# A change to a kernel

A Trainium2 kernel in raw Bass. Each change is traced through the code before it is run; then its result is given, and at the end why.

## The inputs

From the reference program:

~~~python
kernel_name = 'mk_adaln_ffn_d1_seqx_r4_9eb8d8'
~~~

The reference program's inputs, by name, type and shape:

~~~text
x: float32 [4, 512, 512]
itok_B_0_6: int32 [4]
L0_cond_W: float32 [512, 512]
L0_cond_A: float32 [8, 16, 512]
L0_cond_Bm: float32 [8, 512, 16]
L0_cond_scalings: float32 [8]
L0_ffn_amp_w: float32 [512, 512]
L0_ffn_amp_b: float32 [512]
L0_ffn_ph_w: float32 [512, 512]
L0_ffn_ph_b: float32 [512]
L0_ffn_ent_w: float32 [2, 512, 2048]
L0_ffn_ent_b: float32 [2, 2048]
L0_ffn_ent_pw: float32 [2, 2048, 512]
L0_ffn_ent_pb: float32 [2, 512]
L0_ffn_path_w: float32 [2, 2, 512, 512]
L0_ffn_path_b: float32 [2, 2, 512]
L0_ffn_phase: float32 [2, 2, 512]
L0_ffn_ln3_g: float32 [2, 512]
L0_ffn_ln3_b: float32 [2, 512]
L0_ffn_ln4_g: float32 [2, 512]
L0_ffn_ln4_b: float32 [2, 512]
~~~

## The kernel

This version passes the check below. Parts that the changes do not touch are left out, as marked.

~~~python
import concourse.bass as bass
from concourse import mybir
from contextlib import ExitStack
import math
F32 = mybir.dt.float32
F32R = mybir.dt.float32r
I32 = mybir.dt.int32
ACT = mybir.ActivationFunctionType
ALU = mybir.AluOpType
P = 128
D = 512
B = 4
T = 512
KT = D // P
NT = T // P
L = 2
F = 2048
FT = F // P
NADAPT, RANK = 8, 16
EPS = 1e-5
STAGES = 2 * L
RING = 4
PATH_LOAD = ((7, 9, 11, 13), (2, 5, 8, 11))
PATH_TILE = ((8, 11, 13, 15), (3, 6, 9, 12))
NSLICE = 8
AMP_B, PH_B = 0, KT
ENT_B = 2 * KT
# ... lines 28 to 31 left out
SCALE = LN4_B + L * KT
NCOLS = SCALE + 1
ROUND = 1.5 * 2 ** 23
TWO_PI = [6.28125, round((2 * math.pi - 6.28125) * 2 ** 20) / 2 ** 20]
TWO_PI.append(2 * math.pi - sum(TWO_PI))
PI_BELOW = 3.1415925
class Tally:
    def __init__(self, sem):
        self.sem, self.count, self.loop = sem, 0, 0
    def enter(self, loop):
        self.loop, self.start = loop, self.count
    def leave(self, iterations):
        self.loop, self.count = 0, self.start + iterations * (self.count - self.start)
    def inc(self, instruction, engine=None):
        self.count += 1
        instruction.then_inc(self.sem, 1)
        if engine is not None:
            engine.wait_ge(self.sem, self.loop + self.count)
def build(nc, xt, xr, wc, ap, bt, aa, idx, cols, phase, pathb, entpb, gb_rows, ent, path, out):
    ctx = ExitStack()
    with ctx:
        def sb(name, shape, dt=F32):
            return ctx.enter_context(nc.sbuf_tensor(name, shape, dt))
        def sem(name):
            return ctx.enter_context(nc.semaphore(name))
# ... lines 57 to 69 left out
        mb_h = sb("mb_h", [P, KT, 2 * D], F32R)
        mb_l = sb("mb_l", [P, KT, 2 * D], F32R)
        x_h = sb("x_h", [P, KT, T], F32R)
        x_l = sb("x_l", [P, KT, T], F32R)
# ... lines 74 to 79 left out
        amp = sb("amp", [P, KT, T])
# ... lines 81 to 101 left out
        bank = [ctx.enter_context(nc.psum_tensor(f"bank{i}", [P, 512], F32)) for i in range(8)]
# ... lines 103 to 112 left out
        gates = [amp[:, m, :] for m in range(KT)]
        res = raw[:, 0:2, :].rearrange("p a (b c) -> p (a b) c", b=2)
        lsum_first = tile
# ... lines 116 to 118 left out
        STACK = [slice(0, 3 * RANK), slice(64, 64 + 3 * RANK)]
# ... lines 120 to 178 left out
        q_stacked = sem("q_stacked")
        lsum_done = sem("lsum_done")
        lhi = sem("lhi")
        llo = sem("llo")
        xhi = sem("xhi")
        xlo = sem("xlo")
        s_act = sem("s_act")
        abs_done = sem("abs_done")
# ... lines 187 to 193 left out
        STEPS = []
        for l in range(L):
            for k in range(FT):
                if k in PATH_LOAD[l]:
                    STEPS.append(("P", l, PATH_LOAD[l].index(k)))
                STEPS.append(("E", l, k))
        at = {step: g for g, step in enumerate(STEPS)}
        def raw_value(g):
            return 16 * (g // RING + 1)
        def slice_columns(s):
            h, m = divmod(s, KT)
            return slice((1 - h) * D + m * P, (1 - h) * D + (m + 1) * P)
        def lora_tile(c):
            h, k = divmod(c - 1, KT)
            return k, slice((1 - h) * D, (2 - h) * D)
        def stack_rows(c):
            return STACK[(c - 1) // KT]
        def gain_col(st, k):
            if st == 0:
                return None
            base = LN3_G + (st // 2) * KT if st % 2 else LN4_G
            return col[:, base + k:base + k + 1]
        def shift_col(st, k):
            if st == 0:
                return None
            base = LN3_B + (st // 2) * KT if st % 2 else LN4_B
            return col[:, base + k:base + k + 1]
        PATH_U = [2 * l * KT for l in range(L)]
        ENT_U = [(2 * l + 1) * KT for l in range(L)]
        LO_FOLD = 3 * KT
        LORA_GROUPS = ((), (1, 2, 3), (4, 5, 6), (7, 8))
        X_FIRST = (9, 12)
        BIAS_ORDER = (0, 1, 3, 2)
        WARM = 11
        ITEMS = NSLICE
        def order(with_next):
            y = [("Y", st, i) for st in range(STAGES) for i in range(NT)]
            s = [("S", s, 0) for s in range(NSLICE)] if with_next else []
            return y[:12] + s + y[12:]
        LAG = 2
        SELECT_AT = 2
        LORA_AT = 5
        X_AT = (7, 8)
        def transposed(item):
            return item[0] == "Y" and item[1] < STAGES - 1
        block = ctx.enter_context(nc.Block())
        @block.sync
        def _(sp):
            for k in range(KT):
                sp.dma_start(amp[:, k, :], wc[k]).then_inc(w_in[k], 16)
                sp.dma_start(fold[:, k, 0:D], ap[k, :, 0:D]).then_inc(amp_in[k], 16)
                sp.dma_start(fold[:, k, D:2 * D], ap[k, :, D:2 * D]).then_inc(ph_in[k], 16)
            sp.dma_start(gb[0:4, 0, :], phase).then_inc(rows_in, 16)
            sp.dma_start(gb[0:4, 1, :], pathb).then_inc(rows_in, 16)
            sp.dma_start(col[:, :], cols).then_inc(small_in, 16)
            sp.dma_start(idx_i[:, :], idx.partition_broadcast(P)).then_inc(small_in, 16)
            sp.dma_start(b_raw, bt).then_inc(b_in, 16)
            sp.dma_start(a_raw, aa).then_inc(a_in, 16)
            for g, (kind, l, k) in enumerate(STEPS):
                if g == RING - 1:
                    sp.wait_ge(rows_done, L + 1)
                if g >= RING:
                    was, wl, wk = STEPS[g - RING]
                    if was == "E":
                        sp.wait_ge(acc_done, wl * FT + wk + 1)
                    else:
                        sp.wait_ge(scaled, wl * KT + wk + 1)
                sp.dma_start(raw_slot[g % RING], (ent if kind == "E" else path)[l, k]).then_inc(
                    raw_in[g % RING], 16)
                if g == 1:
# ... lines 264 to 266 left out
                if g == RING:
                    sp.wait_ge(lo_done, LO_FOLD)
                    sp.dma_start(amp[:, :, :], xt[0]).then_inc(x_in, 16)
            def batch(b, with_next):
                if with_next:
                    sp.wait_ge(hlo, b * KT + KT)
                    sp.dma_start(amp[:, :, :], xt[bass.ds(b + 1, 1)].rearrange(
                        "a p k t -> (a p) k t")).then_inc(x_in, 16)
                for i in range(NT):
# ... lines 276 to 284 left out
            sp.dma_start(gb[:, :, :], gb_rows.partition_broadcast(P)).then_inc(gb_in, 16)
            sp.wait_ge(acc_done, L * FT)
            sp.dma_start(res, xr[0]).then_inc(res_in, 16)
            with sp.Fori(0, B - 1) as b:
                batch(b, True)
            batch(B - 1, False)
            for i in range(NT):
                sp.wait_ge(stored[i], B * 16)
        @block.gpsimd
        def _(pool):
            own = Tally(pool_chain)
            own.inc(nc.gpsimd.memset(ident[:, :], 0.0), pool)
            nc.gpsimd.affine_select(out=ident[:, :], in_=ident[:, :], compare_op=ALU.not_equal, fill=1.0,
                                    base=0, pattern=[[-1, P]], channel_multiplier=1).then_inc(const_done, 1)
            nc.gpsimd.memset(bias[:, :, :], 0.0).then_inc(const_done, 1)
            nc.gpsimd.memset(half_pi[:, :], math.pi / 2).then_inc(const_done, 1)
            own.inc(nc.gpsimd.memset(minus_quarter[:, :], -0.25), pool)
            nc.gpsimd.iota(target_i[:, :], [[-1, RANK]], base=0, channel_multiplier=1).then_inc(const_done, 1)
            nc.gpsimd.memset(target[:, :], -1000.0).then_inc(const_done, 1)
            own.inc(nc.gpsimd.memset(minus_half[:, :], -0.5), pool)
            own.inc(nc.gpsimd.memset(eps_sum[:, :], D * EPS), pool)
            own.inc(nc.gpsimd.memset(newton_a[:, :], -0.5 * math.sqrt(D)), pool)
            own.inc(nc.gpsimd.memset(newton_b[:, :], 1.5 * math.sqrt(D)), pool)
            nc.gpsimd.memset(corr[:, :], 0.0).then_inc(out_done, NT)
            nc.gpsimd.memset(root[:, :], 0.0).then_inc(v_done, NT)
            for c in range(1, ITEMS + 1):
                k, q = lora_tile(c)
                pool.wait_ge(lhi, c)
                nc.gpsimd.tensor_tensor(mb_l[:, k, q], lsum_first[c % 2], mb_h[:, k, q].bitcast(F32),
                                        ALU.subtract).then_inc(llo, 1)
            for l in range(L):
                pool.wait_ge(mod_in, 2 * (l + 1))
                for k in range(KT):
                    u = PATH_U[l] + k
                    g = at["P", l, k]
                    slot = raw_slot[g % RING].rearrange("p (a b) -> p a b", a=2)
                    pool.wait_ge(raw_in[g % RING], raw_value(g))
                    own.inc(nc.gpsimd.tensor_tensor(slot, slot, mod[:, :, :], ALU.mult), pool)
                    if u >= 2:
                        pool.wait_ge(stage_done, u - 1)
                    elif u == 0:
                        pool.wait_ge(llo, ITEMS)
                    own.inc(nc.gpsimd.tensor_tensor(tile[u % 2], slot[:, 0, :], slot[:, 1, :], ALU.add), pool)
                    diagonal = tile[u % 2][:, k * P:(k + 1) * P]
                    nc.gpsimd.tensor_tensor(diagonal, diagonal, ident[:, :], ALU.add).then_inc(scaled, 1)
            pool.wait_ge(acc_done, L * FT)
            nc.gpsimd.memset(ones, 1.0).then_inc(ones_done, 1)
            def token_scale(b, st, i, tiles=2):
                n = st * NT + i
                c, one = slice(n, n + tiles), slice(0, tiles)
                pool.wait_ge(sq_done, b * 16 + n + tiles)
                own.inc(nc.gpsimd.tensor_tensor(var[:, c], sumsq[:, c], eps_sum[:, one], ALU.add), pool)
                own.inc(nc.gpsimd.tensor_tensor(root[:, c], var[:, c], minus_half[:, one], ALU.pow), pool)
                own.inc(nc.gpsimd.tensor_tensor(corr[:, c], root[:, c], root[:, c], ALU.mult), pool)
                own.inc(nc.gpsimd.tensor_tensor(corr[:, c], corr[:, c], var[:, c], ALU.mult), pool)
                own.inc(nc.gpsimd.tensor_tensor(corr[:, c], corr[:, c], newton_a[:, one], ALU.mult), pool)
                own.inc(nc.gpsimd.tensor_tensor(corr[:, c], corr[:, c], newton_b[:, one], ALU.add), pool)
                nc.gpsimd.tensor_tensor(rstd[:, c], root[:, c], corr[:, c], ALU.mult).then_inc(r_done, 1)
            pool.wait_ge(gb_in, 16)
            links = 6 * STAGES * NT // 2
            def batch(b, with_next):
                for st in range(STAGES):
                    token_scale(b, st, 0)
                    if with_next or st < STAGES - 1:
                        token_scale(b, st, 2)
                    else:
                        token_scale(b, st, 2, 1)
                        token_scale(b, st, 3, 1)
                    if st == 0:
                        pool.wait_ge(res_in, b * 16 + 16)
                        for i in range(NT):
                            nc.gpsimd.tensor_tensor(res[:, i, :], res[:, i, :], gb[:, 1, :],
                                                    ALU.add).then_inc(res_done, 1)
                if with_next:
                    for i in range(NT):
                        pool.wait_ge(gained, b * NT + i + 1)
                        nc.gpsimd.tensor_tensor(res[:, i, :], work[:, i, :], res[:, i, :],
                                                ALU.add).then_inc(out_done, 1)
            with pool.Fori(0, B - 1) as b:
                own.enter(b * links)
                batch(b, True)
# ... lines 366 to 368 left out
        def _(act):
            for k in range(KT):
                act.wait_ge(w_in[k], 16)
                nc.scalar.activation(x_h[:, k, :], amp[:, k, :], ACT.Copy).then_inc(hi_done, 1)
                for landed, c in ((amp_in[k], slice(0, D)), (ph_in[k], slice(D, 2 * D))):
                    act.wait_ge(landed, 16)
                    nc.scalar.activation(mb_h[:, k, c], fold[:, k, c], ACT.Copy).then_inc(hi_done, 1)
            act.wait_ge(b_in, 16)
            nc.scalar.activation(am_h[:, :], b_raw, ACT.Copy).then_inc(b_hi, 1)
            act.wait_ge(reduced, 1)
            nc.scalar.activation(work[0:4, 1, :], gb[0:4, 0, :], ACT.Sin).then_inc(trig, 1)
# ... lines 380 to 384 left out
            def ent_high(slot, e, source, landed):
                act.wait_ge(raw_in[source], landed)
                if e >= RING:
                    act.wait_ge(step_done, e - RING + 1)
                nc.scalar.activation(ring_h[slot], raw_slot[source].rearrange("p (a b) -> p a b", a=2),
                                     ACT.Copy).then_inc(hi_done, 1)
            def ent_split(l, k):
                g = at["E", l, k]
                ent_high(k % RING, l * FT + k, g % RING, raw_value(g))
            def stage_sum(u, source):
                nc.scalar.activation(tile[u % 2], source, ACT.Copy,
                                     accum_out=rowsum[:, u:u + 1]).then_inc(summed, 1)
            def stage_high(u, st, k):
                gain, mean = gain_col(st, k), negmean[:, u:u + 1]
                act.wait_ge(summed, u + 1)
                nc.scalar.activation(mean, rowsum[:, u:u + 1], ACT.Copy, scale=-1.0 / D).then_inc(mean_done, 1)
                act.wait_ge(mean_done, u + 1)
                nc.scalar.activation(tile[u % 2], tile[u % 2], ACT.Identity, bias=mean).then_inc(centred, 1)
                act.wait_ge(centred, u + 1)
                nc.scalar.activation(stage_h[:, st, k, :], tile[u % 2], ACT.Copy,
                                     scale=1.0 if gain is None else gain).then_inc(stage_hi, 1)
            def path_tile(l, k):
                act.wait_ge(scaled, l * KT + k + 1)
                stage_sum(PATH_U[l] + k, tile[k % 2])
                stage_high(PATH_U[l] + k, 2 * l + 1, k)
            def ent_sum(l, k):
                if k == 0:
                    act.wait_ge(step_done, (l + 1) * FT)
                act.wait_ge(stage_done, ENT_U[l] + k - 1)
                stage_sum(ENT_U[l] + k, bank[KT + k][:, :])
            def ent_tile_high(l, k):
                stage_high(ENT_U[l] + k, 2 * l, k)
            def stack_a(bb, source):
                act.wait_ge(a_mm, bb + 1)
                for rows in STACK:
                    nc.scalar.activation(a_stack[rows, :], source[STACK[0], :], ACT.Copy).then_inc(a_stacked, 1)
            def lora_high(bb, c, place):
                act.wait_ge(lsum_done, bb * ITEMS + c)
                k, q = lora_tile(c)
                nc.scalar.activation(mb_h[:, k, q], place[c % 2], ACT.Copy).then_inc(lhi, 1)
            def x_high(bb, half):
                act.wait_ge(x_in, bb * 16 + 16)
                nc.scalar.activation(x_h[:, 2 * half:2 * half + 2, :], amp[:, 2 * half:2 * half + 2, :],
                                     ACT.Copy).then_inc(xhi, 1)
            def gate(bb, s, place):
                m = s % KT
                act.wait_ge(s_mm, bb * NSLICE + s + 1)
                if s < KT:
                    nc.scalar.activation(place[m], bank[m][:, :], ACT.Tanh,
                                         bias=col[:, PH_B + m:PH_B + m + 1]).then_inc(s_act, 1)
                else:
                    nc.scalar.activation(place[m], bank[m][:, :], ACT.Sigmoid,
                                         bias=col[:, AMP_B + m:AMP_B + m + 1]).then_inc(s_act, 1)
            def turn_abs(bb, m, place):
                act.wait_ge(s_act, bb * NSLICE + m + 1)
                nc.scalar.activation(place[m], place[m], ACT.Abs,
                                     bias=minus_quarter[:, :]).then_inc(abs_done, 1)
            def turn_sin(bb, m, place):
                act.wait_ge(abs_done, bb * KT + m + 1)
                nc.scalar.activation(place[m], place[m], ACT.Sin, scale=-math.pi,
                                     bias=half_pi[:, :]).then_inc(sin_done, 1)
            def h_high(bb, m, place):
                act.wait_ge(h_done, bb * KT + m + 1)
                nc.scalar.activation(h_h[:, m, :], place[m], ACT.Copy).then_inc(hhi, 1)
            for k in range(RING):
                ent_split(0, k)
            for m in range(KT):
                act.wait_ge(m_mm, m + 1)
                nc.scalar.activation(fold[:, m, 0:D], bank[m][:, :], ACT.Copy).then_inc(m_act, 1)
            for h in range(2):
                act.wait_ge(q_mm, h + 1)
                nc.scalar.activation(q_h[:, h * D:(h + 1) * D], bank[h][:, :], ACT.Copy).then_inc(q_hi, 1)
            act.wait_ge(scaled_a, 1)
            nc.scalar.activation(am_h[:, :], a_raw, ACT.Copy).then_inc(a_split, 1)
            act.wait_ge(mod_mm, 1)
            for p in range(2):
                nc.scalar.activation(mod[:, p, :], bank[2 + p][:, :], ACT.Copy).then_inc(mod_in, 1)
            stack_a(0, bank[0])
            def ent_and_path(l, k):
                ent_split(l, k)
                if k in PATH_TILE[l]:
                    path_tile(l, PATH_TILE[l].index(k))
            for j in range(RING):
                for c in LORA_GROUPS[j]:
                    lora_high(0, c, lsum_first)
                ent_and_path(0, RING + j)
            for k in range(2 * RING, FT):
                ent_and_path(0, k)
                if k in X_FIRST:
                    x_high(0, X_FIRST.index(k))
            act.wait_ge(mod_mm, 2)
            for p in range(2):
                nc.scalar.activation(mod[:, p, :], bank[2 + p][:, :], ACT.Copy).then_inc(mod_in, 1)
            ent_split(1, 0)
            ent_sum(0, 0)
            ent_sum(0, 1)
            ent_tile_high(0, 0)
            gate(0, 0, gates)
            ent_tile_high(0, 1)
            ent_sum(0, 2)
            ent_split(1, 1)
            ent_tile_high(0, 2)
            gate(0, 1, gates)
            ent_sum(0, 3)
            ent_tile_high(0, 3)
            gate(0, 2, gates)
            ent_split(1, 2)
            gate(0, 3, gates)
            ent_and_path(1, 3)
            for k in range(RING, FT):
                ent_and_path(1, k)
                if k < 2 * RING:
                    turn_abs(0, k - RING, gates)
                elif k < 3 * RING:
                    turn_sin(0, k - 2 * RING, gates)
                elif k == 3 * RING:
                    nc.scalar.activation(unread[:, :], half_pi[:, :], ACT.Sigmoid)
            def bias_row_sum(n):
                st = BIAS_ORDER[n]
                act.wait_ge(bias_mm, n + 1)
                nc.scalar.activation(bias[:, st, :], bank[KT + st][:, :], ACT.Copy,
                                     accum_out=rowsum[:, 16 + st:17 + st]).then_inc(bias_sum, 1)
            ent_sum(1, 0)
# ... lines 508 to 512 left out
            ent_tile_high(1, 2)
            h_high(0, 0, gates)
            gate(0, KT + 1, turn)
            ent_sum(1, 3)
            ent_tile_high(1, 3)
            h_high(0, 1, gates)
            act.wait_ge(acc_done, L * FT)
            gate(0, KT + 2, turn)
            gate(0, KT + 3, turn)
            h_high(0, 2, gates)
            h_high(0, 3, gates)
            for n in range(STAGES):
                bias_row_sum(n)
            def z_high(b, st, i):
                t = st * NT + i
                act.wait_ge(t_mm, b * 12 + t + 1)
                nc.scalar.activation(z_h[:, :, i * P:(i + 1) * P],
                                     bank[4 + t % 2][:, :].rearrange("p (k t) -> p k t", k=KT),
                                     ACT.Copy).then_inc(zhi, 1)
            def square(b, st, i):
                n = st * NT + i
                if n:
                    act.wait_ge(sq_done, b * 16 + n)
                act.wait_ge(v_done, b * 16 + n + 1 + NT)
                nc.scalar.activation(bank[7][:, :], work[:, i, :], ACT.Square,
                                     accum_out=sumsq[:, n:n + 1]).then_inc(sq_done, 1)
            def batch(b, with_next):
                seq = order(with_next)
                for pos, (kind, one, two) in enumerate(seq):
# ... lines 542 to 545 left out
                    else:
                        if one == 2:
                            act.wait_ge(llo, (b + 1) * ITEMS + ITEMS)
                        gate(b + 1, one, turn if one < KT else gates)
                        if 0 < one < KT:
# ... lines 551 to 570 left out
        def _(dve):
            own = Tally(dve_chain)
            ph, kk = gb[0:4, 0, :], work[0:4, 0, :]
            def fold_low(k):
                dve.wait_ge(hi_done, 3 * k + 1)
                nc.vector.tensor_tensor(x_l[:, k, :], amp[:, k, :], x_h[:, k, :].bitcast(F32),
                                        ALU.subtract).then_inc(lo_done, 1)
                for n, c in enumerate((slice(0, D), slice(D, 2 * D))):
                    dve.wait_ge(hi_done, 3 * k + n + 2)
                    nc.vector.tensor_tensor(mb_l[:, k, c], fold[:, k, c], mb_h[:, k, c].bitcast(F32),
                                            ALU.subtract).then_inc(lo_done, 1)
            for k in range(KT):
                fold_low(k)
            dve.wait_ge(b_hi, 1)
            nc.vector.tensor_tensor(am_l[:, :], b_raw, am_h[:, :].bitcast(F32), ALU.subtract).then_inc(b_lo, 1)
            dve.wait_ge(rows_in, 32)
            own.inc(nc.vector.tensor_scalar(kk, ph, 1.0 / (2 * math.pi), ROUND, ALU.mult, ALU.add), dve)
# ... lines 588 to 609 left out
            def select_rows(bb):
                nc.vector.tensor_scalar(select[:, :], target[:, :], idx_f[:, bass.ds(bb, 1)], None,
                                        ALU.is_equal).then_inc(select_done, 1)
            def stack_q(bb, half, source):
                dve.wait_ge(q_sel_mm, 2 * bb + half + 1)
                nc.vector.tensor_copy(q_stack[STACK[half], :], source[STACK[0], :]).then_inc(q_stacked, 1)
            def ent_low(l, k):
                raw2 = raw_slot[at["E", l, k] % RING].rearrange("p (a b) -> p a b", a=2)
                slot, e = k % RING, l * FT + k
                dve.wait_ge(hi_done, LO_FOLD + e + 1)
                nc.vector.tensor_tensor(ring_l[slot], raw2, ring_h[slot].bitcast(F32),
                                        ALU.subtract).then_inc(lo_done, 1)
                if e == 0:
                    dve.wait_ge(entpb_in, 32)
                else:
                    dve.wait_ge(acc_done, e)
                nc.vector.scalar_tensor_tensor(bias[:, 2 * l, :], raw2[:, 1, :], col[:, ENT_B + e:ENT_B + e + 1],
                                               bias[:, 2 * l, :], ALU.mult, ALU.add).then_inc(acc_done, 1)
            def stage_tile(u, st, k):
                t = tile[u % 2]
                gain, shift = gain_col(st, k), shift_col(st, k)
                if shift is not None:
                    dve.wait_ge(centred, u + 1)
                    if st % 2 == 0:
                        dve.wait_ge(acc_done, (st // 2 + 1) * FT)
                    own.inc(nc.vector.scalar_tensor_tensor(bias[:, st, :], t, shift, bias[:, st, :],
                                                           ALU.mult, ALU.add), dve)
                dve.wait_ge(stage_hi, u + 1)
                high = stage_h[:, st, k, :].bitcast(F32)
                if gain is None:
                    low = nc.vector.tensor_tensor(stage_l[:, st, k, :], t, high, ALU.subtract)
                else:
                    low = nc.vector.scalar_tensor_tensor(stage_l[:, st, k, :], t, gain, high,
                                                         ALU.mult, ALU.subtract)
                low.then_inc(stage_done, 1)
            def ent_and_path(l, k):
                ent_low(l, k)
                if k in PATH_TILE[l]:
                    path = PATH_TILE[l].index(k)
                    stage_tile(PATH_U[l] + path, 2 * l + 1, path)
            def lora_sum(bb, c, place, source):
                k, q = lora_tile(c)
                if c > 2:
                    dve.wait_ge(llo, bb * ITEMS + c - 2)
                dve.wait_ge(l_mm, bb * NSLICE + c)
                nc.vector.tensor_tensor(place[c % 2], source, fold[:, k, q], ALU.add).then_inc(lsum_done, 1)
            def lora_low(bb, c, place):
                k, q = lora_tile(c)
                dve.wait_ge(lhi, bb * ITEMS + c)
                nc.vector.tensor_tensor(mb_l[:, k, q], place[c % 2], mb_h[:, k, q].bitcast(F32),
                                        ALU.subtract).then_inc(llo, 1)
            def x_low(bb, half):
                s = slice(2 * half, 2 * half + 2)
                dve.wait_ge(xhi, bb * 2 + half + 1)
                nc.vector.tensor_tensor(x_l[:, s, :], amp[:, s, :], x_h[:, s, :].bitcast(F32),
                                        ALU.subtract).then_inc(xlo, 1)
            for k in range(RING):
                ent_low(0, k)
            for m in range(KT):
                dve.wait_ge(m_mm, KT + m + 1)
                nc.vector.tensor_copy(fold[:, m, D:2 * D], bank[KT + m][:, :]).then_inc(m_dve, 1)
            select_rows(0)
            for h in range(2):
                dve.wait_ge(q_hi, h + 1)
                nc.vector.tensor_tensor(q_l[:, h * D:(h + 1) * D], bank[h][:, :],
                                        q_h[:, h * D:(h + 1) * D].bitcast(F32), ALU.subtract).then_inc(q_lo, 1)
            dve.wait_ge(a_split, 1)
            nc.vector.tensor_tensor(am_l[:, :], a_raw, am_h[:, :].bitcast(F32), ALU.subtract).then_inc(a_split, 1)
            dve.wait_ge(m_act, KT)
            for j in range(RING):
                if j == 0:
                    stack_q(0, 0, bank[1])
                    stack_q(0, 1, bank[2])
                for c in LORA_GROUPS[j]:
                    lora_sum(0, c, lsum_first, bank[(c + 2) % 4][:, :])
                ent_and_path(0, RING + j)
            def ent_tile(l, k):
                stage_tile(ENT_U[l] + k, 2 * l, k)
            def h_product(bb, m, place, gate):
                dve.wait_ge(sin_done, bb * KT + m + 1)
                dve.wait_ge(s_act, bb * NSLICE + KT + m + 1)
                nc.vector.scalar_tensor_tensor(place[m], place[m], math.sqrt(2), gate[m],
                                               ALU.mult, ALU.mult).then_inc(h_done, 1)
            def h_low(bb, m, place):
                dve.wait_ge(hhi, bb * KT + m + 1)
                nc.vector.tensor_tensor(h_l[:, m, :], place[m], h_h[:, m, :].bitcast(F32),
                                        ALU.subtract).then_inc(hlo, 1)
            for k in range(2 * RING, FT):
                ent_and_path(0, k)
                if k in X_FIRST:
                    x_low(0, X_FIRST.index(k))
            ent_low(1, 0)
            ent_tile(0, 0)
            ent_tile(0, 1)
            ent_low(1, 1)
            ent_tile(0, 2)
            ent_tile(0, 3)
            for k in range(2, FT):
                ent_and_path(1, k)
            ent_tile(1, 0)
            ent_tile(1, 1)
            h_product(0, 0, gates, turn)
            ent_tile(1, 2)
            h_low(0, 0, gates)
            h_product(0, 1, gates, turn)
            ent_tile(1, 3)
            h_low(0, 1, gates)
            h_product(0, 2, gates, turn)
            def bias_centre(n):
                st = BIAS_ORDER[n]
                c = slice(16 + st, 17 + st)
                dve.wait_ge(bias_sum, n + 1)
                own.inc(nc.vector.tensor_scalar(negmean[:, c], rowsum[:, c], -1.0 / D, None, ALU.mult), dve)
                nc.vector.tensor_scalar(bias[:, st, :], bias[:, st, :], negmean[:, c], None,
                                        ALU.add).then_inc(bias_done, 1)
            h_product(0, 3, gates, turn)
            h_low(0, 2, gates)
            h_low(0, 3, gates)
            for n in range(STAGES):
                bias_centre(n)
            dve.wait_ge(bias_done, STAGES)
            def stage_out(b, st, i):
                n = st * NT + i
                dve.wait_ge(y_mm, b * 16 + n + 1)
                if st == 0:
                    dve.wait_ge(out_done, b * NT + i + 1)
                    nc.vector.tensor_tensor(work[:, i, :], bank[i][:, :], bias[:, st, :],
                                            ALU.add).then_inc(v_done, 1)
                else:
                    dve.wait_ge(r_done, b * 8 + (n - NT) // 2 + 1)
                    nc.vector.scalar_tensor_tensor(work[:, i, :], bank[i][:, :], rstd[:, n - NT:n - NT + 1],
                                                   bias[:, st, :], ALU.mult, ALU.add).then_inc(v_done, 1)
            def z_low(b, st, i):
                t = st * NT + i
                dve.wait_ge(zhi, b * 12 + t + 1)
                nc.vector.tensor_tensor(z_l[:, :, i * P:(i + 1) * P],
                                        bank[4 + t % 2][:, :].rearrange("p (k t) -> p k t", k=KT),
                                        z_h[:, :, i * P:(i + 1) * P].bitcast(F32), ALU.subtract).then_inc(zlo, 1)
            def gain_out(b, i, alone=False):
                n = (STAGES - 1) * NT + i
                dve.wait_ge(r_done, b * 8 + n // 2 + 1 + (alone and i == NT - 1))
                nc.vector.scalar_tensor_tensor(work[:, i, :], work[:, i, :], rstd[:, n:n + 1], gb[:, 0, :],
                                               ALU.mult, ALU.mult).then_inc(gained, 1)
            def finish(b, i):
                dve.wait_ge(gained, b * NT + i + 1)
                dve.wait_ge(res_done, b * NT + i + 1)
                nc.vector.tensor_tensor(res[:, i, :], work[:, i, :], res[:, i, :], ALU.add).then_inc(out_done, 1)
# ... lines 757 to 797 left out
        def _(pe):
            def split_product(dst, parts):
                passes = [(a, b) for lh, ll, rh, rl in parts for a, b in ((lh, rh), (lh, rl), (ll, rh))]
                for n, (a, b) in enumerate(passes):
                    last = nc.tensor.matmul(dst, a, b, start=n == 0, stop=n == len(passes) - 1)
                return last
            def fold_step(slot_h, slot_l, rhs_h, rhs_l, first_bank, first, final, each=None, identity=False):
                for m in range(KT):
                    s = slice(m * P, (m + 1) * P)
                    if identity:
                        nc.tensor.matmul(bank[first_bank + m][:, s], ident[:, :], ident[:, :], start=False,
                                         stop=False)
                    passes = ((slot_h[:, s], rhs_h), (slot_h[:, s], rhs_l), (slot_l[:, s], rhs_h))
                    for n, (a, b) in enumerate(passes):
                        last = nc.tensor.matmul(bank[first_bank + m][:, :], a, b, start=first and n == 0,
                                                stop=final and n == 2)
                    if each is not None and final:
                        last.then_inc(each, 1)
                return last
            pe.wait_ge(const_done, 1)
            for n in range(WARM):
                nc.tensor.matmul(bank[0][:, 0:P], ident[:, :], ident[:, :], start=n == 0, stop=n == WARM - 1)
            for k in range(KT):
                for h in range(2):
                    c = slice(h * D, (h + 1) * D)
                    pe.wait_ge(lo_done, 3 * k + h + 2)
                    fold_step(x_h[:, k, :], x_l[:, k, :], mb_h[:, k, c], mb_l[:, k, c], h * KT,
                              k == 0, k == KT - 1, m_mm)
            pe.wait_ge(b_lo, 1)
            for h in range(2):
                pe.wait_ge(m_act, h + 1)
                c = slice(h * D, (h + 1) * D)
                split_product(bank[h][:, :], [
                    (am_h[:, k * P:(k + 1) * P], am_l[:, k * P:(k + 1) * P], mb_h[:, k, c], mb_l[:, k, c])
                    for k in range(KT)]).then_inc(q_mm, 1)
            def spread_mod(l, first_bank):
                for p in range(2):
                    row = 2 * l + p
                    last = nc.tensor.matmul(bank[first_bank + p][:, :], ident[0:4, row:row + 1].to_broadcast([4, P]),
                                            mod_rows, start=True, stop=True)
                last.then_inc(mod_mm, 1)
            def ent_step(l, j, value, first, final):
                pe.wait_ge(lo_done, LO_FOLD + value)
                fold_step(ring_h[j][:, 0, :], ring_l[j][:, 0, :], ring_h[j][:, 1, :], ring_l[j][:, 1, :],
                          KT, first, final, identity=final).then_inc(step_done, 1)
            def ent_rest(l):
                with pe.Fori(0, FT // RING - 2) as i:
                    for j in range(RING):
                        ent_step(l, j, l * FT + RING + j + 1 + i * RING, False, False)
            def ent_last(l):
                for j in range(RING):
                    ent_step(l, j, (l + 1) * FT - RING + j + 1, False, j == RING - 1)
            def select_a(bb, dst):
                pe.wait_ge(select_done, bb + 1)
                nc.tensor.matmul(dst[STACK[0], :], pick_a_high, am_h[:, :], start=True, stop=False)
                nc.tensor.matmul(dst[STACK[0], :], pick_a_low, am_l[:, :], start=False,
                                 stop=True).then_inc(a_mm, 1)
            def select_q(bb, half, dst):
                c = slice((1 - half) * D, (2 - half) * D)
                nc.tensor.matmul(dst[STACK[0], :], pick_q_high, q_h[:, c], start=True, stop=False)
                nc.tensor.matmul(dst[STACK[0], :], pick_q_low, q_l[:, c], start=False,
                                 stop=True).then_inc(q_sel_mm, 1)
            def lora_product(bb, c, dst):
                k, _ = lora_tile(c)
                rows = stack_rows(c)
                if c == 1:
                    pe.wait_ge(a_stacked, 2 * bb + 2)
                    pe.wait_ge(q_stacked, 2 * bb + 2)
                nc.tensor.matmul(dst, a_stack[rows, k * P:(k + 1) * P], q_stack[rows, :], start=True,
                                 stop=True).then_inc(l_mm, 1)
            pe.wait_ge(rows_done, 1)
            pe.wait_ge(m_act, KT)
            spread_mod(0, 2)
            pe.wait_ge(m_dve, KT)
            for j in range(RING):
                ent_step(0, j, j + 1, j == 0, False)
                if j == 0:
                    pe.wait_ge(a_split, 2)
                    pe.wait_ge(q_lo, 2)
                    select_a(0, bank[0])
                    select_q(0, 0, bank[1])
                    pe.wait_ge(mod_in, 2)
                    select_q(0, 1, bank[2])
                for c in LORA_GROUPS[j]:
                    if c > 4:
                        pe.wait_ge(lsum_done, c - 4)
                    lora_product(0, c, bank[(c + 2) % 4][:, :])
            ent_rest(0)
            pe.wait_ge(lsum_done, ITEMS)
            spread_mod(1, 2)
            ent_last(0)
            def slice_product(bb, s, dst):
                c = slice_columns(s)
                if s == 0:
                    pe.wait_ge(xlo, bb * 2 + 2)
                    pe.wait_ge(llo, bb * ITEMS + KT)
                if s == KT:
                    pe.wait_ge(llo, bb * ITEMS + ITEMS)
                split_product(dst, [(mb_h[:, k, c], mb_l[:, k, c], x_h[:, k, :], x_l[:, k, :])
                                    for k in range(KT)]).then_inc(s_mm, 1)
            for s in range(KT):
                if s == 2:
                    pe.wait_ge(mod_in, 4)
                slice_product(0, s, bank[s][:, :])
            pe.wait_ge(summed, ENT_U[0] + KT)
            for j in range(RING):
                ent_step(1, j, FT + j + 1, j == 0, False)
            ent_rest(1)
            ent_last(1)
            def spread_bias(n):
                st = BIAS_ORDER[n]
                pe.wait_ge(stage_done, STAGES * KT if st == 2 else ENT_U[1])
                nc.tensor.matmul(bank[KT + st][:, :], ones, bias[:, st, :], start=True,
                                 stop=True).then_inc(bias_mm, 1)
            for m in range(KT):
                pe.wait_ge(s_act, m + 1)
                slice_product(0, KT + m, bank[m][:, :])
# ... lines 915 to 918 left out
            def stage_product(b, st, i, with_next):
                n = st * NT + i
                s = slice(i * P, (i + 1) * P)
                if st == 0:
                    if i == 0:
                        pe.wait_ge(s_act, b * NSLICE + NSLICE)
                        pe.wait_ge(hlo, b * KT + KT)
                    src_h, src_l = h_h, h_l
                else:
                    pe.wait_ge(zlo, b * 12 + n - NT + 1)
                    src_h, src_l = z_h, z_l
# ... lines 930 to 934 left out
            def transpose_tile(b, st, i):
                t = st * NT + i
                pe.wait_ge(v_done, b * 16 + t + 1 + NT)
                if t >= 2:
                    pe.wait_ge(zlo, b * 12 + t - 1)
                for k in range(KT):
                    last = nc.tensor.transpose(bank[4 + t % 2][:, k * P:(k + 1) * P], work[:, i, k * P:(k + 1) * P],
                                               ident[:, :])
                last.then_inc(t_mm, 1)
            def batch(b, with_next):
                seq = order(with_next)
                for pos, (kind, one, two) in enumerate(seq):
# ... lines 947 to 965 left out
                    if with_next and LORA_AT <= pos < LORA_AT + NSLICE:
                        c = pos - LORA_AT + 1
                        if c > 1:
                            pe.wait_ge(lsum_done, (b + 1) * ITEMS + c - 1)
                        lora_product(b + 1, c, bank[6][:, :])
            with pe.Fori(0, B - 1) as b:
                batch(b, True)
            batch(B - 1, False)
def kernel(**inputs):
# ... lines 975 to 977 left out
    def a(name):
        return np.asarray(inputs[name])
    def columns(v, tiles):
        return v.reshape(-1, tiles, P).transpose(2, 0, 1).reshape(P, -1)
# ... lines 982 to 1005 left out
    for name, v in arrays.items():
        v = np.ascontiguousarray(v)
        sent["in_" + name] = v
        args.append(nc.dram_tensor("in_" + name, v.shape, mybir.dt.from_np(v.dtype), kind="ExternalInput").ap())
    out = nc.dram_tensor("out_0", (B, P, NT, D), F32, kind="ExternalOutput").ap()
# ... lines 1011 to 1014 left out
~~~

## The check

Each version is built for the chip and then run in the instruction-level simulator with its race detector on. The run must end, and the outputs must be finite and agree with the reference within bounds. A version can fail by a data race, a semaphore race, a deadlock, NaN or inf, wrong values, a read of memory that it has not written, or a refusal by the build. The simulator fills memory that was never written with NaN and refuses most reads of bytes that still belong to an earlier tile.

## Change 1, to the kernel above

~~~diff
--- before.py
+++ after.py
@@ -206,6 +206,8 @@
         def lora_tile(c):
             h, k = divmod(c - 1, KT)
             return k, slice((1 - h) * D, (2 - h) * D)
+        def first_bank(c):
+            return (c + 2) % 4 if c <= KT else (c - 1) % 2
         def stack_rows(c):
             return STACK[(c - 1) // KT]
         def gain_col(st, k):
@@ -221,8 +223,9 @@
         PATH_U = [2 * l * KT for l in range(L)]
         ENT_U = [(2 * l + 1) * KT for l in range(L)]
         LO_FOLD = 3 * KT
-        LORA_GROUPS = ((), (1, 2, 3), (4, 5, 6), (7, 8))
-        X_FIRST = (9, 12)
+        LORA_EARLY = {1: (1, 2), 2: (3, 4)}
+        LORA_LATE = {12: (5, 6), 13: (7, 8)}
+        X_FIRST = (8, 9, 10, 11)
         BIAS_ORDER = (0, 1, 3, 2)
         WARM = 11
         ITEMS = NSLICE
@@ -233,7 +236,7 @@
         LAG = 2
         SELECT_AT = 2
         LORA_AT = 5
-        X_AT = (7, 8)
+        X_AT = (1, 2, 3, 4)
         def transposed(item):
             return item[0] == "Y" and item[1] < STAGES - 1
         block = ctx.enter_context(nc.Block())
@@ -307,11 +310,6 @@
             own.inc(nc.gpsimd.memset(newton_b[:, :], 1.5 * math.sqrt(D)), pool)
             nc.gpsimd.memset(corr[:, :], 0.0).then_inc(out_done, NT)
             nc.gpsimd.memset(root[:, :], 0.0).then_inc(v_done, NT)
-            for c in range(1, ITEMS + 1):
-                k, q = lora_tile(c)
-                pool.wait_ge(lhi, c)
-                nc.gpsimd.tensor_tensor(mb_l[:, k, q], lsum_first[c % 2], mb_h[:, k, q].bitcast(F32),
-                                        ALU.subtract).then_inc(llo, 1)
             for l in range(L):
                 pool.wait_ge(mod_in, 2 * (l + 1))
                 for k in range(KT):
@@ -323,7 +321,7 @@
                     if u >= 2:
                         pool.wait_ge(stage_done, u - 1)
                     elif u == 0:
-                        pool.wait_ge(llo, ITEMS)
+                        pool.wait_ge(llo, KT)
                     own.inc(nc.gpsimd.tensor_tensor(tile[u % 2], slot[:, 0, :], slot[:, 1, :], ALU.add), pool)
                     diagonal = tile[u % 2][:, k * P:(k + 1) * P]
                     nc.gpsimd.tensor_tensor(diagonal, diagonal, ident[:, :], ALU.add).then_inc(scaled, 1)
@@ -422,10 +420,9 @@
                 act.wait_ge(lsum_done, bb * ITEMS + c)
                 k, q = lora_tile(c)
                 nc.scalar.activation(mb_h[:, k, q], place[c % 2], ACT.Copy).then_inc(lhi, 1)
-            def x_high(bb, half):
+            def x_high(bb, k):
                 act.wait_ge(x_in, bb * 16 + 16)
-                nc.scalar.activation(x_h[:, 2 * half:2 * half + 2, :], amp[:, 2 * half:2 * half + 2, :],
-                                     ACT.Copy).then_inc(xhi, 1)
+                nc.scalar.activation(x_h[:, k, :], amp[:, k, :], ACT.Copy).then_inc(xhi, 1)
             def gate(bb, s, place):
                 m = s % KT
                 act.wait_ge(s_mm, bb * NSLICE + s + 1)
@@ -465,10 +462,12 @@
                 if k in PATH_TILE[l]:
                     path_tile(l, PATH_TILE[l].index(k))
             for j in range(RING):
-                for c in LORA_GROUPS[j]:
+                for c in LORA_EARLY.get(j, ()):
                     lora_high(0, c, lsum_first)
                 ent_and_path(0, RING + j)
             for k in range(2 * RING, FT):
+                for c in LORA_LATE.get(k, ()):
+                    lora_high(0, c, gates)
                 ent_and_path(0, k)
                 if k in X_FIRST:
                     x_high(0, X_FIRST.index(k))
@@ -479,6 +478,7 @@
             ent_sum(0, 0)
             ent_sum(0, 1)
             ent_tile_high(0, 0)
+            act.wait_ge(llo, ITEMS)
             gate(0, 0, gates)
             ent_tile_high(0, 1)
             ent_sum(0, 2)
@@ -658,10 +658,9 @@
                 dve.wait_ge(lhi, bb * ITEMS + c)
                 nc.vector.tensor_tensor(mb_l[:, k, q], place[c % 2], mb_h[:, k, q].bitcast(F32),
                                         ALU.subtract).then_inc(llo, 1)
-            def x_low(bb, half):
-                s = slice(2 * half, 2 * half + 2)
-                dve.wait_ge(xhi, bb * 2 + half + 1)
-                nc.vector.tensor_tensor(x_l[:, s, :], amp[:, s, :], x_h[:, s, :].bitcast(F32),
+            def x_low(bb, k):
+                dve.wait_ge(xhi, bb * KT + k + 1)
+                nc.vector.tensor_tensor(x_l[:, k, :], amp[:, k, :], x_h[:, k, :].bitcast(F32),
                                         ALU.subtract).then_inc(xlo, 1)
             for k in range(RING):
                 ent_low(0, k)
@@ -680,8 +679,11 @@
                 if j == 0:
                     stack_q(0, 0, bank[1])
                     stack_q(0, 1, bank[2])
-                for c in LORA_GROUPS[j]:
-                    lora_sum(0, c, lsum_first, bank[(c + 2) % 4][:, :])
+                early = LORA_EARLY.get(j, ())
+                for c in early:
+                    lora_sum(0, c, lsum_first, bank[first_bank(c)][:, :])
+                for c in early:
+                    lora_low(0, c, lsum_first)
                 ent_and_path(0, RING + j)
             def ent_tile(l, k):
                 stage_tile(ENT_U[l] + k, 2 * l, k)
@@ -695,6 +697,13 @@
                 nc.vector.tensor_tensor(h_l[:, m, :], place[m], h_h[:, m, :].bitcast(F32),
                                         ALU.subtract).then_inc(hlo, 1)
             for k in range(2 * RING, FT):
+                late = LORA_LATE.get(k, ())
+                if 5 in late:
+                    dve.wait_ge(xlo, KT)
+                for c in late:
+                    lora_sum(0, c, gates, bank[first_bank(c)][:, :])
+                for c in late:
+                    lora_low(0, c, gates)
                 ent_and_path(0, k)
                 if k in X_FIRST:
                     x_low(0, X_FIRST.index(k))
@@ -847,6 +856,10 @@
             def ent_last(l):
                 for j in range(RING):
                     ent_step(l, j, (l + 1) * FT - RING + j + 1, False, j == RING - 1)
+                    for c in LORA_LATE.get(FT - RING + j, ()) if l == 0 else ():
+                        if c > 6:
+                            pe.wait_ge(lsum_done, c - 2)
+                        lora_product(0, c, bank[first_bank(c)][:, :])
             def select_a(bb, dst):
                 pe.wait_ge(select_done, bb + 1)
                 nc.tensor.matmul(dst[STACK[0], :], pick_a_high, am_h[:, :], start=True, stop=False)
@@ -878,24 +891,24 @@
                     select_q(0, 0, bank[1])
                     pe.wait_ge(mod_in, 2)
                     select_q(0, 1, bank[2])
-                for c in LORA_GROUPS[j]:
-                    if c > 4:
-                        pe.wait_ge(lsum_done, c - 4)
-                    lora_product(0, c, bank[(c + 2) % 4][:, :])
+                for c in LORA_EARLY.get(j, ()):
+                    lora_product(0, c, bank[first_bank(c)][:, :])
             ent_rest(0)
-            pe.wait_ge(lsum_done, ITEMS)
+            pe.wait_ge(lsum_done, KT)
             spread_mod(1, 2)
             ent_last(0)
             def slice_product(bb, s, dst):
                 c = slice_columns(s)
                 if s == 0:
-                    pe.wait_ge(xlo, bb * 2 + 2)
+                    pe.wait_ge(xlo, bb * KT + KT)
                     pe.wait_ge(llo, bb * ITEMS + KT)
                 if s == KT:
                     pe.wait_ge(llo, bb * ITEMS + ITEMS)
                 split_product(dst, [(mb_h[:, k, c], mb_l[:, k, c], x_h[:, k, :], x_l[:, k, :])
                                     for k in range(KT)]).then_inc(s_mm, 1)
             for s in range(KT):
+                if s == 0:
+                    pe.wait_ge(lsum_done, ITEMS)
                 if s == 2:
                     pe.wait_ge(mod_in, 4)
                 slice_product(0, s, bank[s][:, :])
~~~

### Trace

1. Hunks in order.
 - `first_bank(c)` is new: c=1..4 give banks 3,0,1,2; c=5..8 give 0,1,0,1.
 - `LORA_GROUPS` becomes `LORA_EARLY = {1: (1, 2), 2: (3, 4)}` and `LORA_LATE = {12: (5, 6), 13: (7, 8)}`; `X_FIRST` becomes (8, 9, 10, 11).
 - `X_AT` becomes four positions.
 - Pool loses its `lhi` waits, its `mb_l` subtracts and their `llo` increments; the `u == 0` wait becomes `llo >= 4`.
 - `x_high` and `x_low` work on one k each (`xhi`, `xlo`).
 - Act: early `lora_high` through `tile`, late through `gates` (`amp`); `gate(0, 0)` is preceded by `llo >= 8`.
 - DVE: early and late `lora_sum` plus `lora_low`, the late ones behind `xlo >= 4`.
 - PE: `ent_last(0)` issues products 5..8; `spread_mod(1, 2)` waits `lsum_done >= 4`; `xlo` becomes `bb * KT + KT`; the first slices wait `lsum_done >= 8`.

2. `X_AT` is consumed in the omitted parts of `batch`, so its positions cannot be checked here. The printed counts agree: four `xhi` and four `xlo` increments per batch would match `bb * KT + k + 1` and `bb * KT + KT`.

3. Early banks. Does product 1 overwrite unread data in bank 3? PE waited `mod_in >= 2` before `select_q(0, 1, bank[2])`, which closes bank 3. For c=1, PE waits `a_stacked >= 2` and `q_stacked >= 2`, so the selections in banks 0, 1 and 2 have been read before products 2, 3 and 4. `q_lo >= 2` covers the older q reads. No conflict.

4. Early values. At j=1, DVE does sum 1 into `tile[1]` and sum 2 into `tile[0]`, then lows 1 and 2, waiting `lhi` 1 and 2. Act supplies those after `lsum_done` 1 and 2. At j=2, sum 3 waits `llo >= 1` and sum 4 waits `llo >= 2`, so the tiles are free. Pool's removed increments are replaced by `lora_low`, one per c, and `llo` reaches 4. Pool's u=0 sum into `tile[0]` waits for exactly that. This part progresses.

5. Early progress on PE: `ent_step(0, 1, 2)` needs `lo_done >= 12 + 2`. DVE did `ent_low(0, 0..3)` before the j loop, so `lo_done` is at least 16 there. Products 1 to 4 therefore issue while DVE waits on `l_mm`. The early placement works because DVE runs four tiles ahead of PE's step.

6. X tiles. `x_high(0, 0..3)` follow tiles 8..11 and wait `x_in >= 16`. The load is issued at g=4 behind `lo_done >= 12`. Old `x_h`/`x_l` reads finished before `m_mm`, which both Act and DVE waited for. `x_low` gives `xlo` = 4 after tile 11.

7. Late place. Does `lora_sum(0, 5, gates, ...)` overwrite `amp[:, 1, :]` while it is read? `dve.wait_ge(xlo, KT)` follows all `x_low` reads, each of which waited for its `xhi`. `gate(0, 0, gates)` overwrites `amp[:, 0, :]` only after `llo >= 8`. The buffer is ordered, provided the instructions get that far.

8. Late banks. PE waits `lsum_done >= 4` before `spread_mod`, covering the earlier reads of banks 0..3. Products 5 and 6 use banks 0 and 1; 7 waits `lsum_done >= 5` and 8 waits `>= 6`. `spread_mod` uses banks 2 and 3. No overwrite.

9. Late progress: is product 5 reachable when DVE asks for it? DVE, at k=12, runs in this order:
 - `dve.wait_ge(xlo, KT)`;
 - `lora_sum(0, 5, ...)`, which waits `llo >= 3` and then `l_mm >= 5`;
 - sum 6 and both lows;
 - only then `ent_and_path(0, 12)`, whose `ent_low` increments `lo_done` for e=12.

 Before k=12, the increments are 12 from `fold_low` and 12 from `ent_low` with e=0..11, so `lo_done` = 24.

10. PE side. `ent_rest(0)` runs i=0,1 with values `RING + j + 1 + i * RING` = 5..8 and 9..12; the last needs `lo_done >= 24` and passes. Then `ent_last(0)` at j=0 calls `ent_step(0, 0, 16 - 4 + 0 + 1, ...)` = value 13, whose first line is `pe.wait_ge(lo_done, LO_FOLD + value)`, i.e. 25. The loop over `LORA_LATE.get(12)`, which issues product 5, stands after this step. At that point `l_mm` = 4, from products 1..4.

11. The cycle is thus: DVE waits for `l_mm` = 5 before making `lo_done` = 25; PE waits for `lo_done` = 25 before making `l_mm` = 5. Can another engine break it? The only printed increments of `l_mm` are in `lora_product`. Printed `lo_done` increments are the DVE fold and entity lows. The omitted DVE setup lines cannot be read, but the exact mapping of tile e to `LO_FOLD + e + 1` leaves no spare increment.

12. Act is caught as well. At k=12 it runs `lora_high(0, 5, gates)`, waiting `lsum_done >= 5`, before `ent_split(0, 12)`. So `hi_done` for e=12 is also withheld. `ring_h[0]` for tile 12 needs `step_done >= 9`, which PE has supplied, so ring capacity is not the cause; queue placement is.

13. Does anything fail before this? Path tile 0 at k=8 needs `scaled >= 1`, from Pool after `mod_in >= 2` and `llo >= 4`, both met. Path tile 1 at k=11 has u=1 and needs no `stage_done`. SP loads through the entity tile 12 wait on accumulations and scalings already done. Each engine reaches the k=12 point.

14. Weighing: the bank and buffer reuse examined is ordered. The wait between `l_mm >= 5` on DVE and `lo_done >= 25` on PE is circular on every schedule, since each queue's wait blocks what follows it. The forecast is a deadlock in the first pass over tile 12, before any output is stored.

Verdict before the run: it deadlocks (chance of passing: 2 in 100).

### Result

The version deadlocked.

~~~text
DeadlockException: Deadlock detected!
simulate(): machine quiescent with 43 timeline(s) still parked — deadlock:
  core 0 I-111: parked on SemWait { wait: SyncWait { sync_type: semaphore, id: 138, ant_name: Some("acc_done"), wait_mode: sem_ge_imm, wait_value: Some(13), wait_reg: None }, receive_overhead_ns: 0 }
  core 0 I-1543: parked on SemWait { wait: SyncWait { sync_type: semaphore, id: 161, ant_name: Some("l_mm"), wait_mode: sem_ge_imm, wait_value: Some(5), wait_reg: None }, receive_overhead_ns: 7 }
  core 0 I-2407: parked on SemWait { wait: SyncWait { sync_type: semaphore, id: 136, ant_name: Some("lo_done"), wait_mode: sem_ge_imm, wait_value: Some(25), wait_reg: None }, receive_overhead_ns: 29 }
~~~

## Trying a fix

Steps 9 to 11 found this fault: DVE holds at `l_mm` 5 and PE at `lo_done` 25; `acc_done` 13 is the entity load held behind them. Issuing each late group before its `ent_step` supplies the product and keeps DVE's and Act's placement; later groups need it too.

~~~diff
--- before.py
+++ after.py
@@ -856,9 +856,9 @@
             def ent_last(l):
                 for j in range(RING):
-                    ent_step(l, j, (l + 1) * FT - RING + j + 1, False, j == RING - 1)
                     for c in LORA_LATE.get(FT - RING + j, ()) if l == 0 else ():
                         if c > 6:
                             pe.wait_ge(lsum_done, c - 2)
                         lora_product(0, c, bank[first_bank(c)][:, :])
+                    ent_step(l, j, (l + 1) * FT - RING + j + 1, False, j == RING - 1)
             def select_a(bb, dst):
                 pe.wait_ge(select_done, bb + 1)
~~~

Products 5 and 6 now need only `lsum_done >= 4`, already met, so DVE can pass `l_mm >= 5` and reach `lo_done` 25. Products 7 and 8 wait for sums 5 and 6, which DVE makes before tile 12's low part, so no new cycle forms. Counts and banks stay as they were. The remaining risk is a fault hidden behind the deadlock, in left-out batch lines that use `X_AT`, or in an alias of `fold` or the stacks. Chance of passing: 84 in 100.

The patched version passed the check.

The run confirms that all four late products are reached and that the outputs agree; the patched version was not run on a chip. The patch cures the fault. It gives up DVE's lead: tile 12's low part now waits for PE to finish tile 11. By the printed waits, moving Act's and DVE's late blocks behind `ent_and_path(0, k)` would break the cycle too. "need only `lsum_done >= 4`" is false: `ent_rest(0)`'s `lo_done >= 24` stands before them too. The named alias risks concern left-out lines.

## Why change 1 failed

The waits in this code decide the case: an in-order queue must not wait for a product whose producer stands behind a count that the same queue makes later. Before the change, PE's step j needed only `LO_FOLD + j + 1`, and DVE had already made the lows of tiles 0 to 3 when it waited for products in the j loop. In `ent_last` that lead of four tiles is gone.

A chip would hang as well: the code's waits are unsatisfiable, and the Trainium skill's page on debugging hangs names that as a cause.

The trace in hindsight. The forecast was right. Steps 9 and 10 decided it, and step 12 added Act's part. Step 6 has a false reason: "which both Act and DVE waited for". Act waits only `m_mm` 1 to 4 of 8, and the h=1 folds still read `x_h` after that; its later `q_mm` waits order those reads. The result settles step 11's doubt about omitted `lo_done` increments: PE is parked at 25. Step 2 rests on left-out lines of `batch`. The deadlock did not test it; the patched version ran through them and passed, which bears out the agreement of the counts but does not show the positions.

To carry over. When work is moved later into loops on several in-order queues, compare the semaphore count each queue has produced before its new wait with the count the producer needs before it issues the awaited instruction, on every engine in the chain.
